# A change to a kernel

A Trainium2 kernel in raw Bass. Each change is traced through the code before it is run; then its result is given, and at the end why.

## The inputs

The reference program's inputs, by name, type and shape:

~~~text
x: float32 [32, 56, 512]
ctx_4096: float32 [32, 1500, 512]
L0_xattn_Wq: float32 [512, 512]
L0_xattn_bq: float32 [512]
L0_xattn_Wk: float32 [512, 512]
L0_xattn_bk: float32 [512]
L0_ffn_sign: float32 [512, 512]
L0_ffn_scale: float32 []
~~~

## The kernel

This version passes the check below.

~~~python
from contextlib import ExitStack
import concourse.bass as bass
from concourse import mybir
F32 = mybir.dt.float32
F32R = mybir.dt.float32r
ALU = mybir.AluOpType
ACT = mybir.ActivationFunctionType
AX_X = mybir.AxisListType.X
HALF = 64
QUAD = 32
QUADS = 4
GROUPS = 3
SLOTS = 8
LOW = -1e30
def xattn_ffn_kernel(nc, x, ctx_in, Wq, bq, Wk, bk, sign, scale, out):
    B, T, D = x.shape
    S = ctx_in.shape[1]
    STEPS = B // 2
    C = D // 128
    J = D // QUAD
    KT_N = 12
    Q = S // KT_N
    KPG = KT_N // GROUPS
    GK = KPG * Q
    R = HALF + T
    SCALE = float(D) ** -0.5
    EPS = 1e-5
    MAIN = Q // 16 * 16
    REST = Q - (QUADS - 1) * QUAD
    GAPS = QUAD - REST
    assert Q * KT_N == S and 96 < Q < 128 and T <= HALF and STEPS % 2 == 0 and J == 2 * SLOTS
    x_v = x.rearrange("(n b) t d -> n b t d", b=2)
    out_v = out.rearrange("(n b) t d -> n b t d", b=2)
    ctx_rows = ctx_in.rearrange("b s d -> (b s) d")
    with ExitStack() as stack:
        def sb(name, shape):
            return stack.enter_context(nc.sbuf_tensor(name, shape, F32))
        def sb_r(name, shape):
            return stack.enter_context(nc.sbuf_tensor(name, shape, F32R))
        def pb(name, shape):
            return stack.enter_context(nc.psum_tensor(name, shape, F32))
        def sem(name):
            return stack.enter_context(nc.semaphore(name))
        keys = [sb(f"keys{i}", [128, 2, KT_N, D]) for i in range(2)]
        turned = sb("turned", [128, SLOTS, 2, KT_N, QUAD])
        wk = keys[1][:, 0, 0:C, :]
        wq = keys[1][:, 1, 0:C, :]
        signs = keys[1][:, 0, KPG:KPG + C, :]
        wqk = sb("wqk", [128, C, D])
        qbias = sb("qbias", [128, C])
        crep = sb("crep", [128, D])
        cconst = sb("cconst", [128, 1])
        bqc = sb("bqc", [128, C])
        bkc = sb("bkc", [128, C])
        bprod = sb("bprod", [128, C])
        bsum = sb("bsum", [128, 1])
        signs_high = sb_r("signs_high", [128, C, D])
        signs_low = sb_r("signs_low", [128, C, D])
        gain_in = sb("gain_in", [1, 1])
        gain = sb("gain", [128, 1])
        gabs = sb("gabs", [128, 1])
        gexp = sb("gexp", [128, 1])
        glog = sb("glog", [128, 1])
        softplus = sb("softplus", [128, 1])
        ones = sb("ones", [128, 128])
        ident = sb("ident", [128, 128])
        minus_half = sb("minus_half", [128, 1])
        eps = sb("eps", [128, 1])
        x_norm = sb("x_norm", [128, D])
        x_res = sb("x_res", [128, D])
        xn = sb("xn", [128, D])
        xnT = sb("xnT", [128, C, 128])
        cprod = sb("cprod", [128, D])
        crow = [sb(f"crow{i}", [128, 1]) for i in range(2)]
        qT = sb("qT", [128, QUADS, C, 2, T])
        gmax = sb("gmax", [128, QUADS])
        smax = sb("smax", [128, 1])
        cmax = sb("cmax", [128, 1])
        ebias = sb("ebias", [128, 1])
        gsum = sb("gsum", [128, GROUPS])
        rsum = sb("rsum", [128, 1])
        rinv = sb("rinv", [128, 1])
        probs = sb("probs", [128, KT_N, 128])
        bkrep = probs[:, 0:C, :]
        probsT = sb("probsT", [128, KT_N, R])
        x1 = sb("x1", [128, D])
        x1n = sb("x1n", [128, D])
        x1nT_high = sb_r("x1nT_high", [128, C, R])
        x1nT_low = sb_r("x1nT_low", [128, C, R])
        result = sb("result", [128, D])
        xstat = sb("xstat", [128, 6])
        xmv = sb("xmv", [128, 2])
        xvar = sb("xvar", [128, 1])
        xrstd = sb("xrstd", [128, 1])
        ystat = sb("ystat", [128, 6])
        ymv = sb("ymv", [128, 2])
        yvar = sb("yvar", [128, 1])
        yrstd = sb("yrstd", [128, 1])
        scores = pb("scores", [128, QUADS, 512])
        bank_a = pb("bank_a", [128, 512])
        bank_b = pb("bank_b", [128, 512])
        bank_c = pb("bank_c", [128, 512])
        attended = pb("attended", [128, 512])
        wk_loaded = sem("wk_loaded")
        wq_loaded = sem("wq_loaded")
        b_loaded = sem("b_loaded")
        sign_loaded = sem("sign_loaded")
        gain_loaded = sem("gain_loaded")
        keys_loaded = [sem(f"keys_loaded{i}") for i in range(2)]
        x_norm_loaded = sem("x_norm_loaded")
        x_res_loaded = sem("x_res_loaded")
        out_stored = sem("out_stored")
        consts_ready = sem("consts_ready")
        ident_zero = sem("ident_zero")
        x_zeroed = sem("x_zeroed")
        bprod_ready = sem("bprod_ready")
        bsum_ready = sem("bsum_ready")
        brep_ready = sem("brep_ready")
        setup_small = sem("setup_small")
        smalls_copied = sem("smalls_copied")
        setup_mm = sem("setup_mm")
        wqk_act = sem("wqk_act")
        wqk_dve = sem("wqk_dve")
        psum_zeroed = sem("psum_zeroed")
        psum_set = sem("psum_set")
        gain_copied = sem("gain_copied")
        gabs_ready = sem("gabs_ready")
        gexp_ready = sem("gexp_ready")
        glog_ready = sem("glog_ready")
        softplus_ready = sem("softplus_ready")
        signs_high_ready = sem("signs_high_ready")
        signs_split = sem("signs_split")
        turned_ready = sem("turned_ready")
        turned_used = sem("turned_used")
        xstat_ready = sem("xstat_ready")
        xmv_ready = sem("xmv_ready")
        xvar_ready = sem("xvar_ready")
        xrstd_ready = sem("xrstd_ready")
        xn_ready = sem("xn_ready")
        crow_ready = sem("crow_ready")
        xT_full = sem("xT_full")
        xT_copied = sem("xT_copied")
        q_full = sem("q_full")
        q_copied = sem("q_copied")
        q_spread_act = sem("q_spread_act")
        q_spread_dve = sem("q_spread_dve")
        gmax_ready = sem("gmax_ready")
        smax_ready = sem("smax_ready")
        cmax_ready = sem("cmax_ready")
        ebias_ready = sem("ebias_ready")
        exp_ready = sem("exp_ready")
        rsum_ready = sem("rsum_ready")
        rinv_ready = sem("rinv_ready")
        probsT_full = sem("probsT_full")
        probsT_copied = sem("probsT_copied")
        attended_group = sem("attended_group")
        x1_ready = sem("x1_ready")
        ystat_ready = sem("ystat_ready")
        ymv_ready = sem("ymv_ready")
        yvar_ready = sem("yvar_ready")
        yrstd_ready = sem("yrstd_ready")
        x1n_ready = sem("x1n_ready")
        yT_full = sem("yT_full")
        y_high_ready = sem("y_high_ready")
        y_low_ready = sem("y_low_ready")
        ffn_full = sem("ffn_full")
        result_ready = sem("result_ready")
        block = stack.enter_context(nc.Block())
        def over_steps(engine, step):
            step(0, 0, 0)
            with engine.Fori(0, STEPS // 2 - 2) as i:
                step(i * 2 + 1, 1, i)
                step(i * 2 + 2, 0, i + 1)
            step(STEPS - 3, 1, STEPS // 2 - 2)
            step(STEPS - 2, 0, STEPS // 2 - 1)
            step(STEPS - 1, 1, STEPS // 2 - 1)
        def is_first(p):
            return isinstance(p, int) and p == 0
        def is_last(p, back=0):
            return isinstance(p, int) and p >= STEPS - 1 - back
        @block.sync
        def _(sp):
            def load_keys(p, par, g):
                for b in range(2):
                    dst = keys[par][:, b, KPG * g:KPG * (g + 1), :].rearrange("q k d -> q (k d)")
                    at = p * (2 * S) + (b * S + g * GK)
                    if is_last(p) and b == 1 and g == GROUPS - 1:
                        src = ctx_rows[at:at + GK, :].rearrange("(q k) d -> q (k d)", k=KPG)
                        sp.dma_start(dst[0:MAIN], src[0:MAIN]).then_inc(keys_loaded[par], 16)
                        sp.dma_start(dst[MAIN:Q], src[MAIN:Q]).then_inc(keys_loaded[par], 16)
                    else:
                        src = ctx_rows[bass.ds(at, 128 * KPG), :].rearrange("(q k) d -> q (k d)", k=KPG)
                        sp.dma_start(dst, src).then_inc(keys_loaded[par], 16)
            def load_x(p, dst, loaded):
                src = x_v[bass.ds(p, 1)].rearrange("n b t d -> (n b) t d")
                for b in range(2):
                    sp.dma_start(dst[b * HALF:b * HALF + T, :], src[b]).then_inc(loaded, 16)
            def store(p):
                dst = out_v[bass.ds(p, 1)].rearrange("n b t d -> (n b) t d")
                for b in range(2):
                    sp.dma_start(dst[b], result[b * HALF:b * HALF + T, :]).then_inc(out_stored, 16)
            sp.dma_start(wk, Wk.rearrange("(p c) x -> p c x", c=C)).then_inc(wk_loaded, 16)
            sp.dma_start(bqc[:], bq.rearrange("(p c) -> p c", c=C)).then_inc(b_loaded, 16)
            sp.dma_start(bkc[:], bk.rearrange("(p c) -> p c", c=C)).then_inc(b_loaded, 16)
            sp.dma_start(wq, Wq.rearrange("(p c) x -> p c x", c=C)).then_inc(wq_loaded, 16)
            sp.dma_start(gain_in[:], scale.rearrange("(a b) -> a b", a=1)).then_inc(gain_loaded, 16)
            sp.wait_ge(x_zeroed, 2)
            load_x(0, x_norm, x_norm_loaded)
            load_x(0, x_res, x_res_loaded)
            for g in range(GROUPS):
                load_keys(0, 0, g)
            sp.dma_start(signs, sign.rearrange("(c p) o -> p c o", p=128)).then_inc(sign_loaded, 16)
            sp.wait_ge(xn_ready, 1)
            load_x(1, x_norm, x_norm_loaded)
            sp.wait_ge(setup_mm, C)
            sp.wait_ge(signs_split, 1)
            for g in range(GROUPS):
                load_keys(1, 1, g)
            def step(p, par, half):
                if not is_first(p):
                    sp.wait_ge(x1_ready, p)
                    load_x(p, x_res, x_res_loaded)
                if not is_last(p, 1):
                    sp.wait_ge(xn_ready, p + 2)
                    load_x(p + 2, x_norm, x_norm_loaded)
                if not is_first(p):
                    sp.wait_ge(result_ready, p)
                    store(p - 1)
                if not is_last(p, 1):
                    for g in range(GROUPS):
                        sp.wait_ge(attended_group, p * GROUPS + g + 1)
                        load_keys(p + 2, par, g)
            over_steps(sp, step)
            sp.wait_ge(result_ready, STEPS)
            store(STEPS - 1)
            sp.wait_ge(out_stored, 32 * STEPS)
        @block.gpsimd
        def _(pool):
            nc.gpsimd.memset(ones[:], 1.0).then_inc(consts_ready, 1)
            nc.gpsimd.memset(x_norm[:], 0.0).then_inc(x_zeroed, 1)
            nc.gpsimd.memset(x_res[:], 0.0).then_inc(x_zeroed, 1)
            nc.gpsimd.memset(ident[:], 0.0).then_inc(ident_zero, 1)
            nc.gpsimd.memset(minus_half[:], -0.5).then_inc(consts_ready, 1)
            nc.gpsimd.memset(eps[:], EPS).then_inc(consts_ready, 1)
            pool.wait_ge(ident_zero, 1)
            nc.gpsimd.affine_select(out=ident[:], in_=ident[:], compare_op=ALU.not_equal, fill=1.0, base=0,
                                    pattern=[[-1, 128]], channel_multiplier=1).then_inc(consts_ready, 1)
            pool.wait_ge(consts_ready, 3)
            def x_rstd(p):
                pool.wait_ge(xmv_ready, p + 1)
                nc.gpsimd.tensor_tensor(xvar[0:R, :], xmv[0:R, 1:2], eps[0:R, :], ALU.add).then_inc(xvar_ready, 1)
                pool.wait_ge(xvar_ready, p + 1)
                nc.gpsimd.tensor_tensor(xrstd[0:R, :], xvar[0:R, :], minus_half[0:R, :],
                                        ALU.pow).then_inc(xrstd_ready, 1)
            def y_rstd(p):
                pool.wait_ge(ymv_ready, p + 1)
                nc.gpsimd.tensor_tensor(yvar[0:R, :], ymv[0:R, 1:2], eps[0:R, :], ALU.add).then_inc(yvar_ready, 1)
                pool.wait_ge(yvar_ready, p + 1)
                nc.gpsimd.tensor_tensor(yrstd[0:R, :], yvar[0:R, :], minus_half[0:R, :],
                                        ALU.pow).then_inc(yrstd_ready, 1)
            x_rstd(0)
            x_rstd(1)
            def step(p, par, half):
                if not is_first(p):
                    y_rstd(p - 1)
                if not is_last(p, 1):
                    x_rstd(p + 2)
            over_steps(pool, step)
            y_rstd(STEPS - 1)
        @block.scalar
        def _(act):
            def copy(out_ap, in_ap):
                return nc.scalar.activation(out_ap, in_ap, ACT.Copy)
            def x_copy(p):
                act.wait_ge(xT_full, p + 1)
                copy(xnT[:, :, 0:R], bank_a[:, 0:C * R].rearrange("p (c r) -> p c r", c=C)).then_inc(xT_copied, 1)
            def q_spread(p):
                act.wait_ge(q_copied, p + 1)
                for i in range(QUADS):
                    f = (i + 1) % QUADS
                    copy(qT[QUAD * i:QUAD * (i + 1), 1, :, :, :],
                         qT[QUAD * f:QUAD * (f + 1), 0, :, :, :]).then_inc(q_spread_act, 1)
            def exps(p):
                act.wait_ge(ebias_ready, p + 1)
                for g in range(GROUPS):
                    nc.scalar.activation(
                        probs[0:R, KPG * g:KPG * (g + 1), :].rearrange("r k (i c) -> r i k c", c=QUAD),
                        scores[0:R, :, KPG * QUAD * g:KPG * QUAD * (g + 1)].rearrange("r i (k c) -> r i k c", c=QUAD),
                        ACT.Exp, bias=ebias[0:R, :], scale=1.0, accum_out=gsum[0:R, g:g + 1]).then_inc(exp_ready, 1)
            def probs_copy(p, g):
                bank = (bank_c, bank_a, bank_b)[g]
                act.wait_ge(probsT_full, p * GROUPS + g + 1)
                copy(probsT[0:Q, KPG * g:KPG * (g + 1), :],
                     bank[0:Q, 0:KPG * R].rearrange("q (k r) -> q k r", r=R)).then_inc(probsT_copied, 1)
            def y_high(p):
                act.wait_ge(yT_full, p + 1)
                copy(x1nT_high[:, :, :],
                     bank_b[:, 0:C * R].rearrange("p (c r) -> p c r", c=C)).then_inc(y_high_ready, 1)
            act.wait_ge(gabs_ready, 1)
            nc.scalar.activation(gexp[:], gabs[:], ACT.Exp, scale=-1.0).then_inc(gexp_ready, 1)
            act.wait_ge(gexp_ready, 1)
            nc.scalar.activation(glog[:], gexp[:], ACT.Ln, bias=1.0).then_inc(glog_ready, 1)
            for xc in (0, 2):
                act.wait_ge(setup_mm, xc + 1)
                nc.scalar.activation(wqk[:, xc, :], scores[:, xc, :], ACT.Copy, scale=SCALE).then_inc(wqk_act, 1)
            x_copy(0)
            act.wait_ge(sign_loaded, 16)
            copy(signs_high[:, :, :], signs).then_inc(signs_high_ready, 1)
            q_spread(0)
            def step(p, par, half):
                if not is_last(p):
                    x_copy(p + 1)
                if not is_first(p):
                    y_high(p - 1)
                exps(p)
                if not is_last(p):
                    q_spread(p + 1)
                for g in range(GROUPS):
                    probs_copy(p, g)
            over_steps(act, step)
            y_high(STEPS - 1)
        @block.vector
        def _(dve):
            def turn(p, par, half, j):
                if not (is_first(p) and j < SLOTS):
                    dve.wait_ge(turned_used, p * J + (j - SLOTS + 1))
                nc.vector.transpose(
                    turned[:, j % SLOTS, :, :, :].rearrange("p b k c -> p (b k) c"),
                    keys[par][:, :, :, QUAD * j:QUAD * (j + 1)].rearrange("p b k c -> p (b k) c")
                ).then_inc(turned_ready, 1)
            def turns(p, par, half, js):
                if js[0] == 0:
                    dve.wait_ge(keys_loaded[par], half * 96 + 96 + (16 if is_last(p) else 0))
                for j in js:
                    turn(p, par, half, j)
            def x_stats(p):
                dve.wait_ge(x_norm_loaded, p * 32 + 32)
                nc.vector.bn_stats(xstat[0:R, :], x_norm[0:R, :]).then_inc(xstat_ready, 1)
            def x_aggregate(p):
                nc.vector.bn_aggr(xmv[0:R, :], xstat[0:R, :]).then_inc(xmv_ready, 1)
            def x_normalise(p):
                dve.wait_ge(xrstd_ready, p + 1)
                if not is_first(p):
                    dve.wait_ge(xT_full, p)
                nc.vector.tensor_scalar(xn[0:R, :], x_norm[0:R, :], xmv[0:R, 0:1], xrstd[0:R, :],
                                        ALU.subtract, ALU.mult).then_inc(xn_ready, 1)
            def c_column(p, par):
                dve.wait_ge(xn_ready, p + 1)
                nc.vector.tensor_tensor_reduce(out=cprod[0:R, :], in0=xn[0:R, :], in1=crep[0:R, :], scale=1.0,
                                               scalar=cconst[0:R, :], op0=ALU.mult, op1=ALU.add,
                                               accum_out=crow[par][0:R, :]).then_inc(crow_ready, 1)
            def q_add(p):
                dve.wait_ge(q_full, p + 1)
                nc.vector.tensor_tensor(qT[:, 0, :, :, :].rearrange("p c b t -> p c (b t)"),
                                        bank_c[:, 0:C * 2 * T].rearrange("p (c n) -> p c n", c=C),
                                        qbias[:, :].rearrange("p (c o) -> p c o", o=1).to_broadcast([128, C, 2 * T]),
                                        ALU.add).then_inc(q_copied, 1)
            def q_spread(p):
                dve.wait_ge(q_copied, p + 1)
                for i in (0, 2):
                    f = (i + 2) % QUADS
                    nc.vector.tensor_copy(qT[QUAD * i:QUAD * (i + 2), 2, :, :, :],
                                          qT[QUAD * f:QUAD * (f + 2), 0, :, :, :]).then_inc(q_spread_dve, 1)
                for i in range(QUADS):
                    f = (i + 3) % QUADS
                    nc.vector.tensor_copy(qT[QUAD * i:QUAD * (i + 1), 3, :, :, :],
                                          qT[QUAD * f:QUAD * (f + 1), 0, :, :, :]).then_inc(q_spread_dve, 1)
            def softmax_bias(p, par):
                dve.wait_ge(turned_used, p * J + J)
                nc.vector.reduce_max(gmax[0:R, :], scores[0:R, :, 0:KT_N * QUAD], AX_X).then_inc(gmax_ready, 1)
                dve.wait_ge(gmax_ready, p + 1)
                nc.vector.reduce_max(smax[0:R, :], gmax[0:R, :], AX_X).then_inc(smax_ready, 1)
                dve.wait_ge(smax_ready, p + 1)
                dve.wait_ge(crow_ready, p + 1)
                nc.vector.tensor_tensor(cmax[0:R, :], smax[0:R, :], crow[par][0:R, :], ALU.add).then_inc(cmax_ready, 1)
                dve.wait_ge(cmax_ready, p + 1)
                nc.vector.tensor_tensor(ebias[0:R, :], crow[par][0:R, :], cmax[0:R, :],
                                        ALU.subtract).then_inc(ebias_ready, 1)
            def row_sums(p):
                dve.wait_ge(exp_ready, (p + 1) * GROUPS)
                nc.vector.reduce_sum(rsum[0:R, :], gsum[0:R, :], AX_X).then_inc(rsum_ready, 1)
                dve.wait_ge(rsum_ready, p + 1)
                nc.vector.reciprocal(rinv[0:R, :], rsum[0:R, :]).then_inc(rinv_ready, 1)
            def residual(p):
                dve.wait_ge(attended_group, p * GROUPS + GROUPS)
                dve.wait_ge(rinv_ready, p + 1)
                dve.wait_ge(x_res_loaded, p * 32 + 32)
                nc.vector.scalar_tensor_tensor(out=x1[0:R, :], in0=attended[0:R, :], scalar=rinv[0:R, :],
                                               in1=x_res[0:R, :], op0=ALU.mult, op1=ALU.add).then_inc(x1_ready, 1)
            def x1_stats(p):
                dve.wait_ge(x1_ready, p + 1)
                nc.vector.bn_stats(ystat[0:R, :], x1[0:R, :]).then_inc(ystat_ready, 1)
            def x1_aggregate(p):
                nc.vector.bn_aggr(ymv[0:R, :], ystat[0:R, :]).then_inc(ymv_ready, 1)
            def x1_normalise(p):
                dve.wait_ge(yrstd_ready, p + 1)
                if not is_first(p):
                    dve.wait_ge(yT_full, p)
                nc.vector.tensor_scalar(x1n[0:R, :], x1[0:R, :], ymv[0:R, 0:1], yrstd[0:R, :],
                                        ALU.subtract, ALU.mult).then_inc(x1n_ready, 1)
            def y_low(p):
                dve.wait_ge(y_high_ready, p + 1)
                nc.vector.tensor_tensor(x1nT_low[:, :, :], bank_b[:, 0:C * R].rearrange("p (c r) -> p c r", c=C),
                                        x1nT_high[:, :, :].bitcast(F32), ALU.subtract).then_inc(y_low_ready, 1)
            def finish(p):
                dve.wait_ge(ffn_full, p + 1)
                if not is_first(p):
                    dve.wait_ge(out_stored, p * 32)
                nc.vector.scalar_tensor_tensor(out=result[0:R, :], in0=bank_a[0:R, :], scalar=softplus[0:R, :],
                                               in1=x1[0:R, :], op0=ALU.mult, op1=ALU.add).then_inc(result_ready, 1)
            dve.wait_ge(b_loaded, 32)
            nc.vector.tensor_tensor(bprod[:], bqc[:], bkc[:], ALU.mult).then_inc(bprod_ready, 1)
            dve.wait_ge(consts_ready, 4)
            for dc in range(C):
                nc.vector.tensor_scalar(bkrep[:, dc, :], ones[:], bkc[:, dc:dc + 1], None,
                                        ALU.mult).then_inc(brep_ready, 1)
            dve.wait_ge(bprod_ready, 1)
            nc.vector.reduce_sum(bsum[:], bprod[:], AX_X).then_inc(bsum_ready, 1)
            x_stats(0)
            dve.wait_ge(xstat_ready, 1)
            x_aggregate(0)
            x_normalise(0)
            dve.wait_ge(setup_small, 1)
            nc.vector.tensor_scalar(qbias[:], attended[:, 2:2 + C], SCALE, None, ALU.mult).then_inc(smalls_copied, 1)
            nc.vector.tensor_scalar(crep[:], bank_c[:, :], SCALE, None, ALU.mult).then_inc(smalls_copied, 1)
            nc.vector.tensor_scalar(cconst[:], attended[:, 0:1], SCALE, None, ALU.mult).then_inc(smalls_copied, 1)
            nc.vector.tensor_copy(gain[:], attended[:, 1:2]).then_inc(gain_copied, 1)
            dve.wait_ge(gain_copied, 1)
            nc.vector.scalar_tensor_tensor(out=gabs[:], in0=gain[:], scalar=-1.0, in1=gain[:],
                                           op0=ALU.mult, op1=ALU.max).then_inc(gabs_ready, 1)
            dve.wait_ge(smalls_copied, 3)
            c_column(0, 0)
            nc.vector.memset(attended[:, :], 0.0).then_inc(psum_zeroed, 1)
            for xc in (1, 3):
                dve.wait_ge(setup_mm, xc + 1)
                nc.vector.tensor_scalar(wqk[:, xc, :], scores[:, xc, :], SCALE, None, ALU.mult).then_inc(wqk_dve, 1)
            dve.wait_ge(glog_ready, 1)
            nc.vector.scalar_tensor_tensor(out=softplus[:], in0=gain[:], scalar=0.0, in1=glog[:],
                                           op0=ALU.max, op1=ALU.add).then_inc(softplus_ready, 1)
            dve.wait_ge(wqk_act, 2)
            dve.wait_ge(wqk_dve, 2)
            nc.vector.memset(scores[:, :, :], 0.0).then_inc(psum_zeroed, 1)
            dve.wait_ge(psum_zeroed, 2)
            nc.vector.memset(
                scores[:, QUADS - 1, 0:KT_N * QUAD].rearrange("p (k c) -> p k c", c=QUAD)[:, :, REST:QUAD],
                LOW).then_inc(psum_set, 1)
            x_stats(1)
            dve.wait_ge(xstat_ready, 2)
            x_aggregate(1)
            q_add(0)
            q_spread(0)
            x_normalise(1)
            c_column(1, 1)
            dve.wait_ge(signs_high_ready, 1)
            nc.vector.tensor_tensor(signs_low[:, :, :], signs, signs_high[:, :, :].bitcast(F32),
                                    ALU.subtract).then_inc(signs_split, 1)
            dve.wait_ge(softplus_ready, 1)
            turns(0, 0, 0, range(0, SLOTS))
            def step(p, par, half):
                first, last = is_first(p), is_last(p)
                turns(p, par, half, (SLOTS, SLOTS + 1))
                if not first:
                    residual(p - 1)
                turns(p, par, half, (SLOTS + 2,))
                if not first:
                    x1_stats(p - 1)
                    dve.wait_ge(ystat_ready, p)
                turns(p, par, half, (SLOTS + 3,))
                if not first:
                    x1_aggregate(p - 1)
                turns(p, par, half, (SLOTS + 4, SLOTS + 5))
                if not first:
                    x1_normalise(p - 1)
                turns(p, par, half, (SLOTS + 6, SLOTS + 7))
                softmax_bias(p, par)
                if not first:
                    y_low(p - 1)
                if not last:
                    q_add(p + 1)
                    q_spread(p + 1)
                if not first:
                    finish(p - 1)
                row_sums(p)
                nxt = (p + 1, 1 - par, half + par)
                if not last:
                    turns(*nxt, (0, 1))
                if not is_last(p, 1):
                    x_stats(p + 2)
                    dve.wait_ge(xstat_ready, p + 3)
                if not last:
                    turns(*nxt, (2,))
                if not is_last(p, 1):
                    x_aggregate(p + 2)
                if not last:
                    turns(*nxt, (3, 4))
                if not is_last(p, 1):
                    x_normalise(p + 2)
                if not last:
                    turns(*nxt, (5,))
                if not is_last(p, 1):
                    c_column(p + 2, par)
                if not last:
                    turns(*nxt, (6, 7))
            over_steps(dve, step)
            p = STEPS - 1
            residual(p)
            x1_stats(p)
            dve.wait_ge(ystat_ready, p + 1)
            x1_aggregate(p)
            x1_normalise(p)
            y_low(p)
            finish(p)
        @block.tensor
        def _(pe):
            def transpose_x(p):
                pe.wait_ge(xn_ready, p + 1)
                for c in range(C):
                    mm = pe.transpose(bank_a[:, c * R:(c + 1) * R], xn[0:R, c * 128:(c + 1) * 128], ident[0:R, 0:R])
                mm.then_inc(xT_full, 1)
            def transpose_y(p):
                pe.wait_ge(x1n_ready, p + 1)
                for c in range(C):
                    mm = pe.transpose(bank_b[:, c * R:(c + 1) * R], x1n[0:R, c * 128:(c + 1) * 128], ident[0:R, 0:R])
                mm.then_inc(yT_full, 1)
            xnT_b = xnT[:, :, :].rearrange("p c (b h) -> p c b h", b=2)
            def queries(p):
                pe.wait_ge(xT_copied, p + 1)
                for yc in range(C):
                    for xc in range(C):
                        mm = pe.matmul(bank_c[:, yc * 2 * T:(yc + 1) * 2 * T], wqk[:, xc, yc * 128:(yc + 1) * 128],
                                       xnT_b[:, xc, :, 0:T], start=(xc == 0), stop=(xc == C - 1))
                mm.then_inc(q_full, 1)
            def transpose_probs(p):
                for g in range(GROUPS):
                    bank = (bank_c, bank_a, bank_b)[g]
                    pe.wait_ge(exp_ready, p * GROUPS + g + 1)
                    if g == 0 and not is_last(p):
                        pe.wait_ge(q_copied, p + 2)
                    if g == 1 and not is_first(p):
                        pe.wait_ge(result_ready, p)
                    for k in range(KPG):
                        mm = pe.transpose(bank[0:Q, k * R:(k + 1) * R], probs[0:R, KPG * g + k, 0:Q], ident[0:R, 0:R])
                    mm.then_inc(probsT_full, 1)
            def attend(p, par):
                if not is_first(p):
                    pe.wait_ge(x1_ready, p)
                for g in range(GROUPS):
                    pe.wait_ge(probsT_copied, p * GROUPS + g + 1)
                    for k in range(KPG * g, KPG * (g + 1)):
                        for b in range(2):
                            mm = pe.matmul(attended[b * HALF:b * HALF + T, :], probsT[0:Q, k, b * HALF:b * HALF + T],
                                           keys[par][0:Q, b, k, :], start=(k == 0), stop=(k == KT_N - 1))
                    mm.then_inc(attended_group, 1)
            def score(p):
                pe.wait_ge(q_spread_act, p * QUADS + QUADS)
                pe.wait_ge(q_spread_dve, p * 6 + 6)
                if not is_first(p):
                    pe.wait_ge(exp_ready, p * GROUPS)
                for j in range(J):
                    pe.wait_ge(turned_ready, p * J + j + 1)
                    for i in range(QUADS):
                        n = REST if i == QUADS - 1 else QUAD
                        rows = slice(QUAD * i, QUAD * (i + 1))
                        columns = scores[:, i, 0:KT_N * QUAD].rearrange("p (k c) -> p k c", c=QUAD)
                        for b in range(2):
                            mm = pe.matmul(columns[b * HALF:b * HALF + T, :, 0:n],
                                           qT[rows, (j - i) % QUADS, j // QUADS, b, :],
                                           turned[rows, j % SLOTS, b, :, 0:n], start=(j == 0), stop=(j == J - 1))
                    mm.then_inc(turned_used, 1)
            def feed_forward(p):
                pe.wait_ge(y_high_ready, p + 1)
                if is_first(p):
                    pe.wait_ge(signs_split, 1)
                for c in range(C):
                    pe.matmul(bank_a[0:R, :], x1nT_high[:, c, :], signs_high[:, c, :], start=(c == 0), stop=False)
                    pe.matmul(bank_a[0:R, :], x1nT_high[:, c, :], signs_low[:, c, :], start=False, stop=False)
                pe.wait_ge(y_low_ready, p + 1)
                for c in range(C):
                    mm = pe.matmul(bank_a[0:R, :], x1nT_low[:, c, :], signs_high[:, c, :], start=False,
                                   stop=(c == C - 1))
                mm.then_inc(ffn_full, 1)
            def keep_warm(bank, times):
                for _ in range(times):
                    pe.matmul(bank[:, 0:128], ones[:, :], ones[:, :], start=True, stop=True)
            pe.wait_ge(consts_ready, 1)
            keep_warm(bank_a, 12)
            pe.wait_ge(b_loaded, 32)
            pe.wait_ge(brep_ready, C)
            pe.wait_ge(wk_loaded, 16)
            for yc in range(C):
                for dc in range(C):
                    pe.matmul(attended[:, 2 + yc:3 + yc], wk[:, dc, yc * 128:(yc + 1) * 128], bqc[:, dc:dc + 1],
                              start=(dc == 0), stop=(dc == C - 1))
            pe.wait_ge(wq_loaded, 16)
            for dc in range(C):
                pe.matmul(bank_c[:, :], bkrep[:, dc, :], wq[:, dc, :], start=(dc == 0), stop=(dc == C - 1))
            pe.wait_ge(consts_ready, 4)
            pe.wait_ge(bsum_ready, 1)
            pe.matmul(attended[:, 0:1], ones[:, :], bsum[:, :], start=True, stop=True)
            pe.wait_ge(gain_loaded, 16)
            pe.matmul(attended[:, 1:2], ones[0:1, :], gain_in[:, :], start=True, stop=True).then_inc(setup_small, 1)
            for xc in range(C):
                for dc in range(C):
                    mm = pe.matmul(scores[:, xc, :], wq[:, dc, xc * 128:(xc + 1) * 128], wk[:, dc, :],
                                   start=(dc == 0), stop=(dc == C - 1))
                mm.then_inc(setup_mm, 1)
            transpose_x(0)
            pe.wait_ge(wqk_act, 2)
            pe.wait_ge(wqk_dve, 2)
            pe.wait_ge(smalls_copied, 3)
            queries(0)
            pe.wait_ge(psum_zeroed, 2)
            pe.wait_ge(psum_set, 1)
            def step(p, par, half):
                first, last = is_first(p), is_last(p)
                score(p)
                if not last:
                    transpose_x(p + 1)
                if not first:
                    transpose_y(p - 1)
                if not last:
                    queries(p + 1)
                if not first:
                    feed_forward(p - 1)
                transpose_probs(p)
                attend(p, par)
            over_steps(pe, step)
            p = STEPS - 1
            keep_warm(scores[:, 0, :], 13)
            transpose_y(p)
            feed_forward(p)
_INS = ["x", "ctx_4096", "L0_xattn_Wq", "L0_xattn_bq", "L0_xattn_Wk", "L0_xattn_bk", "L0_ffn_sign", "L0_ffn_scale"]
def kernel(**inputs):
    import numpy as _np
    import concourse.bacc as _bacc
    from concourse import mybir as _mybir
    from concourse.bass_utils import run_bass_kernel_spmd as _run
    nc = _bacc.Bacc("TRN2", target_bir_lowering=False, num_devices=1)
    arrays, args = {}, []
    for name in _INS:
        a = _np.ascontiguousarray(inputs[name])
        if a.ndim == 0:
            a = a.reshape(1)
        arrays[f"in_{name}"] = a
        args.append(nc.dram_tensor(f"in_{name}", a.shape, _mybir.dt.from_np(a.dtype), kind="ExternalInput").ap())
    args.append(nc.dram_tensor("out_0", inputs["x"].shape, _mybir.dt.from_np(_np.dtype("float32")),
                               kind="ExternalOutput").ap())
    xattn_ffn_kernel(nc, *args)
    r = _run(nc, [arrays], core_ids=[0])
    return r.results[0]["out_0"]
~~~

## The check

Each version is built for the chip and then run in the instruction-level simulator with its race detector on. The run must end, and the outputs must be finite and agree with the reference within bounds. A version can fail by a data race, a semaphore race, a deadlock, NaN or inf, wrong values, a read of memory that it has not written, or a refusal by the build. The simulator fills memory that was never written with NaN and refuses most reads of bytes that still belong to an earlier tile.

## Change 1, to the kernel above

~~~diff
--- before.py
+++ after.py
@@ -288,7 +288,7 @@
                         scores[0:R, :, KPG * QUAD * g:KPG * QUAD * (g + 1)].rearrange("r i (k c) -> r i k c", c=QUAD),
                         ACT.Exp, bias=ebias[0:R, :], scale=1.0, accum_out=gsum[0:R, g:g + 1]).then_inc(exp_ready, 1)
             def probs_copy(p, g):
-                bank = (bank_c, bank_a, bank_b)[g]
+                bank = (bank_b[:, :], scores[:, 0, :], scores[:, 1, :])[g]
                 act.wait_ge(probsT_full, p * GROUPS + g + 1)
                 copy(probsT[0:Q, KPG * g:KPG * (g + 1), :],
                      bank[0:Q, 0:KPG * R].rearrange("q (k r) -> q k r", r=R)).then_inc(probsT_copied, 1)
@@ -514,6 +514,8 @@
         def _(pe):
             def transpose_x(p):
                 pe.wait_ge(xn_ready, p + 1)
+                if not (is_first(p) or isinstance(p, int) and p == 1):
+                    pe.wait_ge(result_ready, p - 1)
                 for c in range(C):
                     mm = pe.transpose(bank_a[:, c * R:(c + 1) * R], xn[0:R, c * 128:(c + 1) * 128], ident[0:R, 0:R])
                 mm.then_inc(xT_full, 1)
@@ -532,12 +534,8 @@
                 mm.then_inc(q_full, 1)
             def transpose_probs(p):
                 for g in range(GROUPS):
-                    bank = (bank_c, bank_a, bank_b)[g]
-                    pe.wait_ge(exp_ready, p * GROUPS + g + 1)
-                    if g == 0 and not is_last(p):
-                        pe.wait_ge(q_copied, p + 2)
-                    if g == 1 and not is_first(p):
-                        pe.wait_ge(result_ready, p)
+                    bank = (bank_b[:, :], scores[:, 0, :], scores[:, 1, :])[g]
+                    pe.wait_ge(exp_ready, p * GROUPS + (1 if g == 0 else GROUPS))
                     for k in range(KPG):
                         mm = pe.transpose(bank[0:Q, k * R:(k + 1) * R], probs[0:R, KPG * g + k, 0:Q], ident[0:R, 0:R])
                     mm.then_inc(probsT_full, 1)
~~~

### Trace

1. The diff in order.
 - `probs_copy`: ACT reads group 0 from `bank_b`, group 1 from `scores` bank 0 and group 2 from `scores` bank 1, in place of `bank_c, bank_a, bank_b`.
 - `transpose_x(p)`: for an argument other than the integers 0 and 1, PE waits for `result_ready` at `p - 1`, before writing `bank_a`.
 - `transpose_probs`: same new banks. The waits on `q_copied, p + 2` and `result_ready, p` go. Groups 1 and 2 wait for `exp_ready` at `p * GROUPS + GROUPS`.

2. Operands. `scores[:, 0, :]` is one 512-word bank per partition. A transpose output is `bank[0:Q, k * R:(k + 1) * R]` with k up to 3 and R at most 128, so it ends at column 512 or earlier, inside one bank. PE writes PSUM and ACT reads it, both legal. `bank_b[:, :]` keeps the same shape.

3. Is group 0 free to take `bank_b`? Its earlier readers are `y_high(p-1)` and `y_low(p-1)`. `feed_forward(p-1)` waits for `y_high_ready` at p and `y_low_ready` at p, and stands before `transpose_probs(p)` on PE. At p = 0 there is no earlier user. The next writer, `transpose_y(p)` in step p+1, comes after `attend(p)`, which waits for `probsT_copied` at 3p+3. Ordered.

4. Are `scores` banks 0 and 1 free for groups 1 and 2? At p = 0 the wait is `exp_ready` 3, so all three exponentials have read the scores; the DVE maximum came before `ebias_ready`, on which they waited. `score(p+1)` overwrites only after `attend(p)` has seen all three copies. Bank ordering holds.

5. Do contents left in `scores` harm the next step? For j = 0, `start=True` clears the bank's bits over the written quadrants and overwrites; banks 0 and 1 use n = 32, so all 384 columns of the real rows are replaced. Padding rows T to 63 lose their zeros and hold transposed probabilities, which are finite. `attend` reads only `b * HALF:b * HALF + T`, so those rows do not reach real rows. The `LOW` columns are in bank 3, untouched.

6. Does removing `q_copied` expose `bank_c`? Its remaining step writer is `queries(p+1)`. Before `queries(2)` in step 1, `score(1)` waits for `q_spread_dve` at 12, whose increments follow DVE's wait on `q_copied` 2. So `q_add(1)` has read `bank_c`. Closed by that wait.

7. With the `result_ready` wait removed, the new wait stands before `transpose_x` writes `bank_a`. What count does it demand? `finish(k)` increments `result_ready` once, so the value after `finish(k)` is k+1. The call in step p is `transpose_x(p + 1)`; inside, `p - 1` therefore means the step number p. The value p comes from `finish(p - 1)`.

8. First trips. Before the loop `transpose_x(0)` is exempt. Step 0 calls `transpose_x(1)`, exempt as an integer 1. Step 1 calls `transpose_x(2)`: the argument is symbolic, `i * 2 + 1 + 1` at i = 0. So PE waits for `result_ready` at 1.

9. Who supplies that 1? Only `finish(0)`, in DVE's step 1, which begins `dve.wait_ge(ffn_full, p + 1)`, here `ffn_full` 1. That increment is the last matmul of `feed_forward(0)`. PE's step 1 reads `score(p)`, `transpose_x(p + 1)`, `transpose_y(p - 1)`, `queries(p + 1)`, `feed_forward(p - 1)`. So `feed_forward(0)` stands behind the waiting `transpose_x(2)` on the same queue.

10. Can DVE get past by another path? No: before `finish(0)`, DVE's step 1 also waits in `x1_normalise(0)` for `yrstd_ready` (which is met) and in `y_low(0)` for `y_high_ready` 1, which needs `yT_full` 1 from `transpose_y(0)`, itself behind the wait. DVE stops at `y_low(0)` and PE at `transpose_x(2)`. A middle step p and the last call, `transpose_x(STEPS - 1)` in step STEPS - 2, ask for the same impossible order. The data hazard on `bank_a` needs only `finish(p - 2)`, value p - 1; the wait asks one more.

11. Does anything fail sooner, in step 0? Its `transpose_x(1)` follows `queries(0)`, which waited for `xT_copied` 1, so `bank_a` is read out. Steps 3 to 5 cover its new PSUM accesses. Nothing earlier was found. The cycle is certain on every schedule, so the forecast is a hang in step 1 with PE stopped on `result_ready`.

Verdict before the run: it deadlocks (chance of passing: 2 in 100).

### Result

The version deadlocked.

~~~text
DeadlockException: Deadlock detected!
simulate(): machine quiescent with 44 timeline(s) still parked — deadlock:
  core 0 I-1674: parked on SemWait { wait: SyncWait { sync_type: semaphore, id: 164, ant_name: Some("result_ready"), wait_mode: sem_ge_reg, wait_value: None, wait_reg: Some("PE_tmp_1477") }, receive_overhead_ns: 29 }
  core 0 I-2777: parked on SemWait { wait: SyncWait { sync_type: semaphore, id: 164, ant_name: Some("result_ready"), wait_mode: sem_ge_reg, wait_value: None, wait_reg: Some("SP_tmp_99") }, receive_overhead_ns: 0 }
  core 0 I-349: parked on SemWait { wait: SyncWait { sync_type: semaphore, id: 133, ant_name: Some("xmv_ready"), wait_mode: sem_ge_reg, wait_value: None, wait_reg: Some("Pool_tmp_346") }, receive_overhead_ns: 35 }
~~~

## Trying a fix

Steps 9 and 10 found this: `I-1674` is PE's `result_ready` wait (`PE_tmp_1477`); `I-2777` and `I-349` are SP and Pool stuck downstream. The repair can ask for `finish(p - 2)` only, and set that guard also before `feed_forward` where no `transpose_x` precedes it.

~~~diff
--- before.py
+++ after.py
@@ -516,5 +516,5 @@
                 pe.wait_ge(xn_ready, p + 1)
                 if not (is_first(p) or isinstance(p, int) and p == 1):
-                    pe.wait_ge(result_ready, p - 1)
+                    pe.wait_ge(result_ready, p - 2)
                 for c in range(C):
                     mm = pe.transpose(bank_a[:, c * R:(c + 1) * R], xn[0:R, c * 128:(c + 1) * 128], ident[0:R, 0:R])
@@ -567,4 +567,6 @@
                     mm.then_inc(turned_used, 1)
             def feed_forward(p):
+                if not is_first(p):
+                    pe.wait_ge(result_ready, p)
                 pe.wait_ge(y_high_ready, p + 1)
                 if is_first(p):
~~~

In step s both new waits ask for s - 1, supplied by `finish(s - 2)` in DVE's step s - 1, whose `ffn_full` comes from PE's previous step, so the cycle is gone. The final `feed_forward` asks for STEPS - 1, from `finish(STEPS - 2)`. The first loop trip waits for zero. The main risk is a hidden fault in the reused `scores` banks, whose padding rows now hold finite probabilities. Chance of passing: 88 in 100.

The patched version passed the check.

The run confirms that the cycle is gone and the new `scores` banks pass; it was not run on a chip. The patch cures the fault and gives up none of the change. No run tested the `feed_forward` hunk alone; it repeats a count for which PE has already waited, except in the last two calls. "The first loop trip waits for zero" holds only for step 1: step 2, in that trip, waits for 1.

## Why change 1 failed

The rule comes from the code: a wait must not need an increment whose producer depends on work that the waiting engine issues later. Before the change, the same count was asked for in `transpose_probs(p)` at group 1, where `feed_forward(p - 1)` had already been issued. A chip would hang too; the Trainium skill's page on debugging hangs lists unsatisfiable semaphore waits as a cause.

The trace in hindsight. The forecast was right. Step 9 decided it, on the count worked out in step 7. Recounted, `finish(p - 2)` gives p - 1, so step 10's "the wait asks one more" holds. The message settles that PE parks on `result_ready` with a register value, which fits the symbolic call in step 8. The pass of the patched version agrees with steps 3 to 6 on the new banks in the simulator; it settles nothing about the chip.

To carry over. When a helper with a semaphore wait is called with p + 1, substitute the caller's argument before counting, then check that the increment's producers do not depend on work that stands later on the waiting engine's own stream.
